# A change to a kernel

A Trainium2 kernel in raw Bass. Each change is traced through the code before it is run; then its result is given, and at the end why.

## The inputs

The reference program's inputs, by name, type and shape:

~~~text
L0_attn_a_x: float32 [16, 512, 256]
L0_attn_a_Wq: float32 [256, 256]
L0_attn_a_bq: float32 [256]
L0_attn_a_Wk: float32 [256, 256]
L0_attn_a_bk: float32 [256]
L0_attn_a_Wv: float32 [256, 256]
L0_attn_a_bv: float32 [256]
L0_attn_a_phase_bias: float32 [256]
L0_attn_b_hormone_vectors: float32 [2, 64]
L0_attn_b_norm_w: float32 [256]
L0_attn_b_in_proj_w: float32 [256, 1024]
L0_attn_b_conv_w: float32 [512, 4]
L0_attn_b_conv_b: float32 [512]
L0_attn_b_x_proj_w: float32 [512, 96]
L0_attn_b_dt_proj_w: float32 [64, 512]
L0_attn_b_dt_proj_b: float32 [512]
L0_attn_b_A_log: float32 [512, 16]
L0_attn_b_D: float32 [512]
L0_attn_b_out_proj_w: float32 [512, 256]
L0_ffn_expert_weights: float32 [2048, 2]
L0_ffn_expert_indices: int32 [2048, 2]
L0_ffn_w1_A: float32 [512, 256]
L0_ffn_w1_B: float32 [512, 1024]
L0_ffn_w2_A: float32 [512, 1024]
L0_ffn_w2_B: float32 [512, 256]
~~~

## The kernel

This version passes the check below. Parts that the changes do not touch are left out, as marked.

~~~python
import concourse.bass as bass
from concourse import mybir
from contextlib import ExitStack
import math
import numpy as np
F32 = mybir.dt.float32
I32 = mybir.dt.int32
F32R = mybir.dt.float32r
ALU = mybir.AluOpType
ACT = mybir.ActivationFunctionType
P = 128
EPS = 1e-5
class Step:
    def __init__(self, base, j, items):
        self.base, self.j, self.items = base, j, items
    def has(self, o):
        return not isinstance(self.base, int) or 0 <= 2 * self.base + self.j + o < self.items
    def reuses(self, o):
        return not isinstance(self.base, int) or 2 * self.base + self.j + o >= 2
    def item(self, o):
        return 2 * self.base + (self.j + o)
    def half(self, o):
        return (self.j + o) % 2
    def turn(self, o):
        return self.base + (self.j + o) // 2
def run_steps(eng, emit, items, ahead, after=0):
    for s in range(-ahead, 2):
        emit(Step(s // 2, s % 2, items))
    pairs = (items - ahead) // 2
    with eng.Fori(1, pairs) as i:
        emit(Step(i, 0, items))
        emit(Step(i, 1, items))
    for s in range(2 * pairs, items + after):
        emit(Step(s // 2, s % 2, items))
def attention(nc, x, wqkT, wvT, bqk, bv, phase, inv_wl, ident, x1):
    NB, S, D = x.shape
    TT, KT = S // P, D // P
    NF = 2 * KT
    MAGIC = 1.5 * 2.0 ** 23
    C1 = 6.28125
    C2 = 2.0 * math.pi - C1
    PI_IN = 3.1415925
    with ExitStack() as ctx:
        def sb(name, shape, dt=F32):
            return ctx.enter_context(nc.sbuf_tensor("a_" + name, shape, dt))
        def sem(name):
            return ctx.enter_context(nc.semaphore("a_" + name))
# ... lines 48 to 79 left out
        ps_t = [ctx.enter_context(nc.psum_tensor(f"a_ps_t{r}", [P, 512], F32)) for r in range(2)]
        ring = [ctx.enter_context(nc.psum_tensor(f"a_ring{r}", [P, 512], F32)) for r in range(2)]
        ps_s = [ctx.enter_context(nc.psum_tensor(f"a_ps_s{r}", [P, 512], F32)) for r in range(2)]
        ps_o = [ctx.enter_context(nc.psum_tensor(f"a_ps_o{r}", [P, 512], F32)) for r in range(2)]
# ... lines 84 to 109 left out
        stored = [sem(f"stored{h}") for h in range(2)]
        def rows(t, b):
            return t[bass.ds(b, 1), :, :].rearrange("a (t p) d -> p (a t) d", p=P)
        block = ctx.enter_context(nc.Block())
        @block.sync
        def _(sp):
# ... lines 116 to 122 left out
            def emit(st):
                if st.has(3):
                    h, n = st.half(3), st.turn(3)
                    if st.reuses(3):
                        sp.wait_ge(xn_ready, TT * (st.item(3) - 1))
                    sp.dma_start(xin[h][:, :, :], rows(x, st.item(3))).then_inc(xin_loaded[h], 16)
                if st.has(0):
                    h, n = st.half(0), st.turn(0)
                    if st.reuses(0):
                        sp.wait_ge(out_free[1], 2 * (st.item(0) - 1))
                    sp.dma_start(xres[h][:, :, :], rows(x, st.item(0))).then_inc(xres_loaded[h], 16)
                    for r in range(2):
                        sp.wait_ge(out_free[r], 2 * st.item(0) + 2)
                    sp.dma_start(rows(x1, st.item(0)), xout[h][:, :, :]).then_inc(stored[h], 16)
            run_steps(sp, emit, NB, 3)
            for h in range(2):
                sp.wait_ge(stored[h], 16 * (NB // 2))
        @block.gpsimd
        def _(pool):
            nc.gpsimd.memset(neg_half[:, :], -0.5).then_inc(consts_set, 1)
            pool.wait_ge(consts_set, 1)
            def emit(st):
                if st.has(3):
                    h = st.half(3)
                    pool.wait_ge(var_done, st.item(3) + 1)
                    nc.gpsimd.tensor_tensor(rstd[h][:, :], var_eps[h][:, :], neg_half[:, :],
                                            ALU.pow).then_inc(rstd_done, 1)
                if st.has(1):
                    h, b = st.half(1), st.item(1)
                    pool.wait_ge(trig_high, 2 * b + 1)
                    nc.gpsimd.tensor_tensor(trig_lo[h][:, 0:NF, :], trig[:, 0:NF, :],
                                            trig_hi[h][:, 0:NF, :].bitcast(F32), ALU.subtract).then_inc(sin_low, 1)
            run_steps(pool, emit, NB, 3)
        @block.vector
        def _(dve):
# ... lines 158 to 168 left out
            def emit(st):
# ... lines 170 to 228 left out
                if st.has(0):
                    h, n, b = st.half(0), st.turn(0), st.item(0)
                    dve.wait_ge(xres_loaded[h], 16 * (n + 1))
                    if st.reuses(0):
                        dve.wait_ge(stored[h], 16 * n)
                    for t in range(TT):
                        r = t % 2
# ... lines 236 to 293 left out
        def _(pe):
            pe.wait_ge(w_loaded, 7 * 16)
            pe.wait_ge(w_split, 1)
            def take(st, use):
                r = use % 2
                pe.wait_ge(ring_free[r], 3 * st.item(1) + use // 2)
                return r
            def emit(st):
                if st.has(1):
# ... lines 303 to 312 left out
                    for v in range(2):
                        r = take(st, NF + v)
                        for u in range(2):
                            t = 2 * v + u
                            for i, (wp, xp, k) in enumerate(parts):
                                ins = nc.tensor.matmul(ring[r][:, u * D:(u + 1) * D],
                                                       xp[:, k, t * P:(t + 1) * P], wp[:, k, 2 * D:3 * D],
                                                       start=(i == 0), stop=(i == len(parts) - 1))
                        ins.then_inc(ring_full[r], 1)
                if st.has(0):
# ... lines 323 to 328 left out
                    for t in range(TT):
                        if t >= 2:
                            pe.wait_ge(probs_ready, TT * b + t - 1)
                        for i, (keys, queries, f) in enumerate(steps):
                            ins = nc.tensor.matmul(ps_s[t % 2][:, :], keys[:, KT + f, t * P:(t + 1) * P],
                                                   queries[:, f, :], start=(i == 0), stop=(i == len(steps) - 1))
                        ins.then_inc(sim_full, 1)
                if st.has(2):
# ... lines 337 to 358 left out
AXIS = mybir.AxisListType
ROUTE = {}
def expert_ffn(nc, tag, x, weights, indices, experts, w1aT, w1b, w2aT, w2b, ident):
    D = x.shape[2]
    TOK, TOPK = weights.shape
    ER, FF = w1b.shape
    E = experts.shape[1]
    R = ER // E
    TS = 256
    HS = TS // P
    NT, KT, FT = TOK // P, D // P, FF // P
    NC = TOPK * NT
    MT = (TOK * TOPK + E * (TS - 1)) // TS
    NH = MT * HS
    QF = FT // 2
    MAGIC = 1.5 * 2.0 ** 23
    XR = 4
    YG = 4
    xf = x.rearrange("b s d -> (b s) d")
    first = "slots" not in ROUTE
    if first:
        ROUTE["slots"] = nc.dram_tensor("r_slots", [P, NH], I32, kind="Internal").ap()
        ROUTE["places"] = nc.dram_tensor("r_places", [P, NC], I32, kind="Internal").ap()
        ROUTE["owner"] = nc.dram_tensor("r_owner", [1, MT], I32, kind="Internal").ap()
    held = []
    y_rows = nc.dram_tensor(tag + "y_rows", [MT * TS, D], F32, kind="Internal").ap()
    with ExitStack() as ctx:
        def sb(name, shape, dt=F32):
            return ctx.enter_context(nc.sbuf_tensor(tag + name, shape, dt))
        def sem(name):
            held.append(nc.alloc_semaphore(tag + name))
            return held[-1]
        def psum(name, shape):
            return ctx.enter_context(nc.psum_tensor(tag + name, shape, F32))
# ... lines 393 to 424 left out
        weighed, added = sem("weighed"), sem("added")
        stored = sem("stored")
        def load_weights(sp):
            for k in range(KT):
                for half in range(2):
                    sp.dma_start(w_1a[:, k, :, half, :],
                                 w1aT[k * P:(k + 1) * P, :].rearrange("p (e r) -> p e r", r=R)).then_inc(w_loaded, 16)
            for half in range(2):
                sp.dma_start(w_1b[half * R:(half + 1) * R, :, :], w1b.rearrange("(e r) f -> r e f", r=R))\
                    .then_inc(up_loaded, 16)
            sp.dma_start(w_2a[:, :, :], w2aT.rearrange("(q p) e -> p q e", p=P)).then_inc(down_loaded, 16)
            for half in range(2):
                sp.dma_start(w_2b[half * R:(half + 1) * R, :, :], w2b.rearrange("(e r) d -> r e d", r=R))\
                    .then_inc(down_loaded, 16)
        if first:
            with ExitStack() as one:
                r_step, r_pairs, r_list, r_stored = (sem(n) for n in ("r_step", "r_pairs", "r_list", "r_stored"))
                def rt(name, shape, dt=F32):
                    return one.enter_context(nc.sbuf_tensor(tag + "r_" + name, shape, dt))
# ... lines 444 to 467 left out
                def _(sp):
                    sp.dma_start(g_i[:, :, :], indices.rearrange("(t p) k -> p t k", p=P)).then_inc(r_loaded, 16)
                    sp.dma_start(ex_sb[:, :], experts).then_inc(r_loaded, 16)
                    sp.dma_start(id_sb[:, :], ident).then_inc(r_loaded, 16)
                    load_weights(sp)
                    sp.wait_ge(r_list, 3)
                    sp.dma_start(ROUTE["slots"], slots[:, :]).then_inc(r_stored, 16)
                    sp.dma_start(ROUTE["places"], places[:, :]).then_inc(r_stored, 16)
                    sp.dma_start(ROUTE["owner"], owner[:, :]).then_inc(r_stored, 16)
                    sp.wait_ge(r_stored, 48)
# ... lines 478 to 603 left out
        def _(sp):
# ... lines 605 to 617 left out
            for t in range(NT):
                sp.wait_ge(added, t + 1)
                sp.dma_start(xf[t * P:(t + 1) * P, :], x_all[:, t, :]).then_inc(stored, 16)
            sp.wait_ge(stored, 16 * NT)
        @block.gpsimd
        def _(pool):
            def fetch(j):
                if j >= XR:
                    pool.wait_ge(xn_ready, j - XR + 1)
                for h in range(HS):
                    n = HS * j + h
                    nc.gpsimd.indirect_dma_start(xg[j % XR][:, h, :], None, xf,
                                                 bass.IndirectOffsetOnAxis(slots[:, n:n + 1], 0))\
                        .then_inc(x_got[j % XR], 16)
            def power(j):
                r = j % 2
                pool.wait_ge(eps_added, j + 1)
                if j >= 2:
                    pool.wait_ge(xn_ready, j - 1)
                nc.gpsimd.tensor_tensor(rstd[r][:, :], var_eps[r][:, :], neg_half[:, :], ALU.pow).then_inc(rstd_done, 1)
            def stage(j):
                e = pool.value_load(owner[0:1, j:j + 1], min_val=0, max_val=E - 1)
                if j >= 2:
                    pool.wait_ge(a_full, j - 1)
                nc.gpsimd.tensor_copy(s_1a[j % 2][:, :, :],
                                      w_1a[:, :, bass.ds(e, 1), :, :].rearrange("p k a h r -> p k (a h r)"))\
                    .then_inc(s_ranked, 1)
                if j >= 2:
                    pool.wait_ge(down_done, 2 * j - 2)
                nc.gpsimd.tensor_copy(s_2a[j % 2][:, :, :], w_2a[:, :, bass.ds(e * R, R)]).then_inc(s_downed, 1)
# ... lines 648 to 673 left out
        def _(dve):
# ... lines 675 to 688 left out
            def normalise(j):
                r = j % 2
                dve.wait_ge(rstd_done, j + 1)
                if j >= 2:
                    dve.wait_ge(xT_full, j - 1)
                for h in range(HS):
                    ins = nc.vector.tensor_scalar(xn[r][:, h, :], xg[j % XR][:, h, :], mv[r][:, h, 0:1],
                                                  rstd[r][:, h:h + 1], ALU.subtract, ALU.mult)
                ins.then_inc(xn_ready, 1)
            def turned(j):
                dve.wait_ge(xT_full, j + 1)
                if j >= 2:
                    dve.wait_ge(a_full, j - 1)
                nc.vector.tensor_copy(xT[j % 2][:, :, :], ps_t[:, :, :]).then_inc(xT_ready, 1)
            def low(j):
                dve.wait_ge(a_high, j + 1)
                half = a_split[j % 2][R:P, :]
                nc.vector.tensor_tensor(half, ps_a[R:P, j % 2, :], half.bitcast(F32), ALU.subtract)\
                    .then_inc(a_ready, 1)
            def ranks_out(j):
                dve.wait_ge(down_done, 2 * j + 2)
                if j >= 2:
                    dve.wait_ge(y_full, j - 1)
                nc.vector.tensor_copy(c_sb[j % 2][:, :], ps_c[:, j % 2, :]).then_inc(c_ready, 1)
            def split(j):
                e = dve.value_load(owner[0:1, j:j + 1], min_val=0, max_val=E - 1)
                dve.wait_ge(s_high, j + 1)
                if j >= 2:
                    dve.wait_ge(up_done, 2 * j - 2)
                nc.vector.tensor_tensor(s_lo[j % 2][:, :], w_1b[:, bass.ds(e, 1), :].rearrange("p a f -> p (a f)"),
                                        s_hi[j % 2][:, :].bitcast(F32), ALU.subtract).then_inc(s_split, 1)
# ... lines 720 to 742 left out
            for t in range(NT):
                dve.wait_ge(y_got[t // YG], 16 * TOPK * YG)
                for k in range(TOPK):
                    if k:
                        dve.wait_ge(weighed, t + 1)
                    nc.vector.scalar_tensor_tensor(out=x_all[:, t, :], in0=y_back[:, k * NT + t, :],
                                                   scalar=g_w[:, t, k:k + 1], in1=x_all[:, t, :], op0=ALU.mult,
                                                   op1=ALU.add).then_inc(added if k else weighed, 1)
        @block.scalar
        def _(act):
            def high(j):
                act.wait_ge(a_full, j + 1)
                if j >= 2:
                    act.wait_ge(up_done, 2 * j - 2)
                nc.scalar.activation(a_split[j % 2][:, :], ps_a[:, j % 2, :], ACT.Copy).then_inc(a_high, 1)
            def bend(j, q):
                act.wait_ge(up_done, 2 * j + q + 1)
                if j:
                    act.wait_ge(down_done, 2 * j + q - 1)
                nc.scalar.activation(hid[q][:, :, :], ps_up[q][:, :, :], ACT.Gelu).then_inc(gelu_done, 1)
            def y_out(j):
                act.wait_ge(y_full, j + 1)
                if j >= 2:
                    act.wait_ge(y_stored[j % 2], 16 * (j // 2))
                nc.scalar.activation(y_sb[j % 2][:, :, :], ps_y[:, :, :], ACT.Copy).then_inc(y_ready, 1)
            def split(j):
                e = act.value_load(owner[0:1, j:j + 1], min_val=0, max_val=E - 1)
                if j >= 2:
                    act.wait_ge(up_done, 2 * j - 2)
                nc.scalar.activation(s_hi[j % 2][:, :], w_1b[:, bass.ds(e, 1), :].rearrange("p a f -> p (a f)"),
                                     ACT.Copy).then_inc(s_high, 1)
# ... lines 774 to 793 left out
            def turn(j):
                pe.wait_ge(xn_ready, j + 1)
                if j:
                    pe.wait_ge(xT_ready, j)
                for k in range(KT):
                    for h in range(HS):
                        ins = nc.tensor.transpose(ps_t[:, k, h * P:(h + 1) * P], xn[j % 2][:, h, k * P:(k + 1) * P],
                                                  id_sb[:, :])
                ins.then_inc(xT_full, 1)
            def ranks(j):
                pe.wait_ge(s_ranked, j + 1)
                pe.wait_ge(xT_ready, j + 1)
                if j >= 2:
                    pe.wait_ge(a_ready, j - 1)
                for k in range(KT):
                    ins = nc.tensor.matmul(ps_a[:, j % 2, :],
                                           s_1a[j % 2][:, k, :],
                                           xT[j % 2][:, k, :], start=(k == 0), stop=(k == KT - 1))
                ins.then_inc(a_full, 1)
# ... lines 813 to 838 left out
            def back(j):
                e = pe.value_load(owner[0:1, j:j + 1], min_val=0, max_val=E - 1)
                pe.wait_ge(c_ready, j + 1)
                if j:
                    pe.wait_ge(y_ready, j)
                for h in range(HS):
                    ins = nc.tensor.matmul(ps_y[:, h, :], c_sb[j % 2][:, h * P:(h + 1) * P],
                                           w_2b[:, bass.ds(e, 1), :].rearrange("p a d -> p (a d)"),
                                           start=True, stop=True)
                ins.then_inc(y_full, 1)
# ... lines 849 to 867 left out
def mamba(nc, x_in, out, w_in, conv_w, conv_b, norm_w, w_x, w_dt, b_dt, a_log, d_skip, w_out,
          pick_bc, sum_n, ident):
    NB, S, D = x_in.shape
    DI = w_out.shape[0]
    K = conv_w.shape[2]
    R = w_dt.shape[0]
    RX = w_x.shape[1]
    N = (RX - R) // 2
    TT, KT, CT = S // P, D // P, DI // P
    CH, Q = 32, P // 32
    G = N // Q
    NP = N // 2
    UN = CT * NP
    PAD = K - 1
    RING = 4
    SR = 2
    TURNS = {
        0: [("T", 0, 1), ("T", 1, 1)],
        1: [("DT", 3, 0), ("U", 0, 1)],
        2: [("U", 1, 1)],
        3: [("Y", 3, -1), ("V", 0, 1)],
        4: [("V", 1, 1)],
        5: [("U", 2, 1), ("O", 0, -1)],
        6: [("U", 3, 1), ("O", 1, -1), ("DU", 3, 0)],
        7: [("V", 2, 1)],
        8: [("V", 3, 1)],
        9: [("Z", 0, 1)],
        10: [("Z", 1, 1)],
        11: [("Y", 0, 0), ("X", 0, 1)],
        12: [("Z", 2, 1)],
        13: [("Z", 3, 1)],
        14: [("B", 0, 1)],
        15: [("DT", 0, 1)],
        18: [("DT", 1, 1)],
        19: [("Y", 1, 0)],
        20: [("DU", 0, 1)],
        22: [("DT", 2, 1)],
        24: [("DU", 1, 1)],
        27: [("Y", 2, 0)],
        28: [("DU", 2, 1)],
    }
    order = [turn for i in sorted(TURNS) for turn in TURNS[i]]
    BANK = {(kind, k): n % 2 for n, (kind, k, _) in enumerate(order)}
    BEFORE = {(kind, k): order[n - 2] if n >= 2 else (*order[n - 2][:2], order[n - 2][2] - 1)
              for n, (kind, k, _) in enumerate(order)}
    assert len(order) % 2 == 0
    with ExitStack() as ctx:
        def sb(name, shape, dt=F32):
            return ctx.enter_context(nc.sbuf_tensor("m_" + name, shape, dt))
        def sem(name):
            return ctx.enter_context(nc.semaphore("m_" + name))
        def psum(name, shape):
            return ctx.enter_context(nc.psum_tensor("m_" + name, shape, F32))
# ... lines 921 to 934 left out
        xin = sb("xin", [P, TT, D])
        xw = sb("xw", [P, TT, D])
        stats = sb("stats", [P, TT, 6])
        mv = sb("mv", [P, TT, 2])
# ... lines 939 to 954 left out
        u_sb = [sb(f"u{h}", [P, CT, S]) for h in range(2)]
        z_sb = [sb(f"z{h}", [P, CT, S]) for h in range(2)]
        bdiag = sb("bdiag", [P, NP // 2, 2 * TT, P])
        duB = sb("duB", [P, SR, 2, TT, P])
# ... lines 959 to 967 left out
        c_rows = nc.dram_tensor("m_c_rows", [N, S], F32, kind="Internal").ap()
# ... lines 969 to 983 left out
        v_full, u_ready = sem("v_full"), sem("u_ready")
        z_full, z_ready = sem("z_full"), sem("z_ready")
        x_full, xd_ready = sem("x_full"), sem("xd_ready")
        b_full, bt_ready, bt_put = sem("b_full"), sem("bt_ready"), sem("bt_put")
        dt_full, dt_part = sem("dt_full"), sem("dt_part")
        du_full, duT_ready = sem("du_full"), sem("duT_ready")
        y_full, gated = sem("y_full"), sem("gated")
        o_full, o_added = sem("o_full"), sem("o_added")
        skipped = sem("skipped")
        sp_abs, sp_exp, sp_sum, sp_log, sp_back = (sem(n) for n in ("sp_abs", "sp_exp", "sp_sum", "sp_log", "sp_back"))
# ... lines 994 to 1005 left out
        res_back = sem("res_back")
        stored = sem("stored")
        NW = 12 + DI // CH
        OVER = {"T": (hT_ready, KT), "U": (up_ready, CT), "V": (u_ready, CT), "Z": (z_ready, CT),
                "X": (xd_ready, 1), "B": (bt_ready, 1), "DT": (dt_part, CT), "DU": (duT_ready, CT),
                "Y": (gated, CT), "O": (o_added, 2)}
        def rows(t, b):
            return t[bass.ds(b, 1), :, :].rearrange("a (t p) d -> p (a t) d", p=P)
        def f_bank(kind, k):
            return ps_f[BANK[kind, k]]
        block = ctx.enter_context(nc.Block())
        @block.sync
        def _(sp):
# ... lines 1019 to 1032 left out
            def count(v):
                return v if isinstance(v, int) else sp.snap(v)
            def c_pair(st, o, n):
                b = st.item(o)
                if st.has(o - 1):
                    sp.wait_ge(weighed, UN * b - NP + n + 1)
                sp.dma_start(c_all[:, n, :, :], c_rows[2 * n:2 * n + 2, :].partition_broadcast(P))\
                    .then_inc(c_loaded[n], 16)
            def emit(st):
                if st.has(0):
                    c_pair(st, 0, NP - 2)
                if st.has(-1):
                    b = st.item(-1)
                    if st.has(1):
                        sp.wait_ge(res_stored, 16 * b + 48)
                    sp.dma_start(xw[:, :, :], rows(out, b)).then_inc(res_back, 16)
                if st.has(0):
                    c_pair(st, 0, NP - 1)
                if st.has(2):
                    b = st.item(2)
                    if st.has(1):
                        sp.wait_ge(t_full, KT * b)
                    sp.dma_start(xin[:, :, :], rows(x_in, b)).then_inc(xin_loaded, 16)
                if st.has(-1):
                    b = st.item(-1)
                    sp.wait_ge(o_added, 2 * b + 2)
                    sp.dma_start(rows(out, b), xw[:, :, :]).then_inc(stored, 16)
                if st.has(1):
                    b = st.item(1)
                    sp.wait_ge(xd_ready, b + 1)
                    for q in range(Q):
                        sp.dma_start(c_rows[G * q:G * q + G, :], xd[bass.ds(R + N + q, G, step=Q), :])\
                            .then_inc(c_stored, 16)
                if st.has(2):
                    b = st.item(2)
                    sp.wait_ge(res_made, b + 1)
                    sp.dma_start(rows(out, b), xw[:, :, :]).then_inc(res_stored, 16)
                if st.has(1):
                    b = st.item(1)
                    drained = count(UN * b - NP + 1) if st.has(0) else 0
                    sp.wait_ge(c_stored, 16 * Q * (b + 1))
                    if st.has(0):
                        sp.wait_ge(weighed, drained)
                    for n in range(NP - 2):
                        c_pair(st, 1, n)
            run_steps(sp, emit, NB, 2, 1)
            sp.wait_ge(stored, 16 * NB)
        @block.gpsimd
        def _(pool):
            pool.wait_ge(consts_set, 3)
            def norm(st):
                b = st.item(2)
                pool.wait_ge(mv_done, b + 1)
                if st.has(1):
                    pool.wait_ge(xh_ready, TT * b)
                nc.gpsimd.tensor_tensor(rrms[:, :], mv[:, :, 1], eps[:, :], ALU.add).then_inc(norm_step, 1)
                nc.gpsimd.tensor_tensor(res_shift[:, :], mv[:, :, 0], minus[:, :], ALU.mult).then_inc(norm_step, 1)
                pool.wait_ge(norm_step, 7 * b + 2)
                nc.gpsimd.tensor_tensor(rstd[:, :], rrms[:, :], neg_half[:, :], ALU.pow).then_inc(norm_step, 1)
                pool.wait_ge(norm_step, 7 * b + 3)
                nc.gpsimd.tensor_tensor(rrms[:, :], rstd[:, :], rstd[:, :], ALU.mult).then_inc(norm_step, 1)
                nc.gpsimd.tensor_tensor(res_scale[:, :], rstd[:, :], minus[:, :], ALU.subtract).then_inc(norm_ready, 1)
                nc.gpsimd.tensor_tensor(res_shift[:, :], res_shift[:, :], rstd[:, :], ALU.mult).then_inc(norm_ready, 1)
                pool.wait_ge(norm_step, 7 * b + 4)
                nc.gpsimd.tensor_tensor(rrms[:, :], rrms[:, :], mv[:, :, 1], ALU.mult).then_inc(norm_step, 1)
                pool.wait_ge(norm_step, 7 * b + 5)
                nc.gpsimd.tensor_tensor(rrms[:, :], rrms[:, :], eps[:, :], ALU.add).then_inc(norm_step, 1)
                pool.wait_ge(norm_step, 7 * b + 6)
                nc.gpsimd.tensor_tensor(rrms[:, :], rrms[:, :], neg_half[:, :], ALU.pow).then_inc(norm_step, 1)
                pool.wait_ge(norm_step, 7 * b + 7)
                pool.wait_ge(norm_ready, 4 * b + 2)
                nc.gpsimd.tensor_tensor(h_scale[:, :], rstd[:, :], rrms[:, :], ALU.mult).then_inc(norm_ready, 1)
                nc.gpsimd.tensor_tensor(h_shift[:, :], res_shift[:, :], rrms[:, :], ALU.mult).then_inc(norm_ready, 1)
            def finish_dt(st, o, k):
                h, b = st.half(o), st.item(o)
                n = CT * b + k
                pool.wait_ge(sp_log, n + 1)
                pool.wait_ge(sp_back, n + 1)
                nc.gpsimd.tensor_tensor(sp_l[:, :], sp_l[:, :], sp_a[:, :], ALU.subtract).then_inc(sp_fix, 1)
                pool.wait_ge(sp_fix, n + 1)
                pool.wait_ge(dt_part, n + 1)
                nc.gpsimd.tensor_tensor(dt_sb[:, k, :], dt_sb[:, k, :], sp_l[:, :], ALU.add).then_inc(dt_ready, 1)
                pool.wait_ge(dt_ready, n + 1)
                if k >= 2 or st.has(o - 1):
                    pool.wait_ge(du_full, n - 1)
                nc.gpsimd.tensor_tensor(du_sb[:, k % 2, :], dt_sb[:, k, :], u_sb[h][:, k, :],
                                        ALU.mult).then_inc(du_ready, 1)
            def emit(st):
                for i in range(UN):
                    if st.has(0):
                        b, n = st.item(0), i % NP
                        pool.wait_ge(scanned, UN * b + i + 1)
                        if i < NP:
                            pool.wait_ge(c_loaded[n], 16 * (b + 1))
                        s = state[:, i % RING, :, :]
                        nc.gpsimd.tensor_tensor(s, s, c_all[:, n, :, :], ALU.mult).then_inc(weighed, 1)
                    if i == 3 and st.has(0):
                        finish_dt(st, 0, 3)
                    if i in (17, 20, 24) and st.has(1):
                        finish_dt(st, 1, (17, 20, 24).index(i))
                    if i == 15 and st.has(2):
                        norm(st)
            run_steps(pool, emit, NB, 2, 1)
        @block.vector
        def _(dve):
            dve.wait_ge(w_loaded, 16 * (9 + CT + Q * (DI // CH)))
            nc.vector.memset(neg_half[:, :], -0.5).then_inc(consts_set, 1)
            nc.vector.memset(minus[:, :], -1.0).then_inc(consts_set, 1)
            nc.vector.memset(eps[:, :], EPS).then_inc(consts_set, 1)
# ... lines 1142 to 1152 left out
            nc.vector.tensor_scalar(aneg[:, :, :], aneg[:, :, :], -1.0, None, ALU.mult).then_inc(a_neg, 1)
            def dt_relu(st, o, k):
                b = st.item(o)
                n = CT * b + k
                dve.wait_ge(sp_exp, n + 1)
                if st.has(o - 1):
                    dve.wait_ge(decay_ready, UN * b - UN + NP * (k + 1))
                nc.vector.scalar_tensor_tensor(out=dt_sb[:, k, :], in0=f_bank("DT", k)[:, :], scalar=0.0,
                                               in1=sp_e[:, :], op0=ALU.max, op1=ALU.add).then_inc(dt_part, 1)
            def y_read(st, o, c):
                b = st.item(o)
                dve.wait_ge(summed, UN * b + NP * (c + 1))
                if c or st.has(o - 1):
                    dve.wait_ge(y_full, CT * b + c)
                nc.vector.tensor_copy(y_sb[:, :, :], ps_y[:, :, :]).then_inc(y_out, 1)
            def gate(st, o, c):
                h, b = st.half(o), st.item(o)
                n = CT * b + c
                f = f_bank("Y", c)
                dve.wait_ge(y_full, n + 1)
                nc.vector.scalar_tensor_tensor(out=f[:, :], in0=u_sb[h][:, c, :], scalar=dsk[:, c:c + 1],
                                               in1=f[:, :], op0=ALU.mult, op1=ALU.add).then_inc(skipped, 1)
                dve.wait_ge(skipped, n + 1)
                dve.wait_ge(z_ready, n + 1)
                nc.vector.tensor_tensor(z_sb[h][:, c, :], f[:, :], z_sb[h][:, c, :], ALU.mult).then_inc(gated, 1)
            def scale(st, o, i):
                h, b = st.half(o), st.item(o)
                c, n, r = i // NP, i % NP, i // 2 % SR
                if n == 0:
                    dve.wait_ge(duT_ready, CT * b + c + 1)
                if i == 0:
                    dve.wait_ge(bt_put, b + 1)
                if i >= 2 * SR or st.has(o - 1):
                    dve.wait_ge(drive_full, UN * b + i - 2 * SR + 1)
                nc.vector.tensor_tensor(duB[:, r, :, :, :], duT[:, c, :, :].unsqueeze(1).to_broadcast([P, 2, TT, P]),
                                        ps_bt[h][:, 2 * n:2 * n + 2, :].unsqueeze(3).to_broadcast([P, 2, TT, P]),
                                        ALU.mult).then_inc(scaled, 1)
            def diagonal(st, o, n):
                h, b = st.half(o), st.item(o)
                dve.wait_ge(bt_ready, b + 1)
                if st.has(o - 1):
                    dve.wait_ge(drive_full, UN * b - NP + n + 1)
                nc.vector.tensor_tensor(bdiag[:, n // 2, :, :], ps_i[:, 0:P].unsqueeze(1).to_broadcast([P, 2 * TT, P]),
                                        bt[h][:, 2 * n:2 * n + 2, :].rearrange("p n t -> p (n t)").unsqueeze(2)
                                        .to_broadcast([P, 2 * TT, P]), ALU.mult).then_inc(b_ready, 1)
            def emit(st):
                for i in range(UN):
# ... lines 1200 to 1215 left out
                        y_read(st, -1, 3)
                    if i in (9, 17, 25) and st.has(0):
                        y_read(st, 0, (i - 9) // 8)
                    if i == 0 and st.has(0):
                        diagonal(st, 0, NP - 1)
                    if i == 2 and st.has(0):
                        dt_relu(st, 0, 3)
                    if i == 4 and st.has(-1):
                        gate(st, -1, 3)
                    if i in (6, 7) and st.has(-1):
                        b, v = st.item(-1), i - 6
                        dve.wait_ge(res_back, 16 * (b + 1))
                        dve.wait_ge(o_full, 2 * b + v + 1)
                        nc.vector.tensor_tensor(xw[:, 2 * v:2 * v + 2, :], xw[:, 2 * v:2 * v + 2, :],
                                                f_bank("O", v)[:, :].rearrange("p (t d) -> p t d", d=D),
                                                ALU.add).then_inc(o_added, 1)
                    if i in (12, 20, 28) and st.has(0):
                        gate(st, 0, (i - 12) // 8)
                    if i == 14 and st.has(2):
                        b = st.item(2)
                        dve.wait_ge(xin_loaded, 16 * (b + 1))
                        if st.has(1):
                            dve.wait_ge(norm_ready, 4 * b)
                        for t in range(TT):
                            nc.vector.bn_stats(stats[:, t, :], xin[:, t, :])
                        dve.drain()
                        for t in range(TT):
                            ins = nc.vector.bn_aggr(mv[:, t, :], stats[:, t, :])
                        ins.then_inc(mv_done, 1)
                    if i in (17, 20, 24) and st.has(1):
                        dt_relu(st, 1, (17, 20, 24).index(i))
                    if i == 25 and st.has(1):
                        dve.wait_ge(bt_ready, st.item(1) + 1)
                        nc.vector.tensor_copy(ps_bt[st.half(1)], bt[st.half(1)][:, :, :]).then_inc(bt_put, 1)
                    if i in (26, 28, 30) and st.has(1):
                        diagonal(st, 1, i - 25)
            run_steps(dve, emit, NB, 2, 1)
        @block.scalar
        def _(act):
            act.wait_ge(w_loaded, 16 * (9 + CT + Q * (DI // CH)))
# ... lines 1256 to 1259 left out
            def decays(st, o, i):
                b = st.item(o)
                c, r = i // NP, i % RING
                if i % NP == 0:
                    act.wait_ge(dt_ready, CT * b + c + 1)
                if i >= RING or st.has(o - 1):
                    act.wait_ge(scanned, UN * b + i - RING + 1)
                for j in range(2):
                    n = 2 * (i % NP) + j
                    ins = nc.scalar.activation(decay[:, r, j, 1:S], dt_sb[:, c, 1:S], ACT.Exp,
                                               scale=aneg[:, c, n:n + 1])
                ins.then_inc(decay_ready, 1)
            def softplus(st, o, k):
                b = st.item(o)
                n = CT * b + k
                f = f_bank("DT", k)
                act.wait_ge(dt_full, n + 1)
                if k or st.has(o - 1):
                    act.wait_ge(dt_ready, n)
                nc.scalar.activation(sp_a[:, :], f[:, :], ACT.Abs).then_inc(sp_abs, 1)
                act.wait_ge(sp_abs, n + 1)
                nc.scalar.activation(sp_e[:, :], sp_a[:, :], ACT.Exp, scale=-1.0).then_inc(sp_exp, 1)
                act.wait_ge(sp_exp, n + 1)
                nc.scalar.activation(sp_a[:, :], sp_e[:, :], ACT.Identity, bias=1.0).then_inc(sp_sum, 1)
                act.wait_ge(sp_sum, n + 1)
                nc.scalar.activation(sp_l[:, :], sp_a[:, :], ACT.Ln).then_inc(sp_log, 1)
                nc.scalar.preload_act_table_set("exp_and_others")
                nc.scalar.activation(sp_a[:, :], sp_a[:, :], ACT.Identity, bias=-1.0).then_inc(sp_back, 1)
            def to_duT(st, o, c):
                b = st.item(o)
                act.wait_ge(du_full, CT * b + c + 1)
                if st.has(o - 1):
                    act.wait_ge(drive_full, UN * b - UN + NP * (c + 1))
                nc.scalar.activation(duT[:, c, :, :].rearrange("p t d -> p (t d)"), f_bank("DU", c)[:, :],
                                     ACT.Copy).then_inc(duT_ready, 1)
            def silu(st, dst, kind, full, done, pair):
                h, b = st.half(1), st.item(1)
                for c in pair:
                    act.wait_ge(full, CT * b + c + 1)
                    if st.reuses(1) and kind == "V":
                        act.wait_ge(gated, CT * (b - 2) + c + 1)
                    if st.reuses(1) and kind == "Z" and c == pair[0]:
                        act.wait_ge(o_full, 2 * (b - 1))
                    bias = cb[:, c:c + 1] if kind == "V" else 0.0
                    nc.scalar.activation(dst[h][:, c, :], f_bank(kind, c)[:, :], ACT.Silu,
                                         bias=bias).then_inc(done, 1)
                nc.scalar.preload_act_table_set("exp_and_others")
            def emit(st):
                for i in range(UN):
# ... lines 1309 to 1312 left out
                    if i == 0 and st.has(1):
                        h, b = st.half(1), st.item(1)
                        for k in range(KT):
                            act.wait_ge(t_full, KT * b + k + 1)
                            if k == 0 and st.has(0):
                                act.wait_ge(z_full, CT * b)
                            nc.scalar.activation(hT[:, k, :], f_bank("T", k)[:, :], ACT.Copy,
                                                 scale=nw[:, k:k + 1]).then_inc(hT_ready, 1)
                    if i == 1 and st.has(0):
                        softplus(st, 0, 3)
                    if i in (1, 2, 5, 6) and st.has(1):
                        b, c = st.item(1), (1, 2, 5, 6).index(i)
                        act.wait_ge(u_full, CT * b + c + 1)
                        if c >= 2:
                            act.wait_ge(v_full, CT * b + c - 1)
                        elif st.has(0):
                            act.wait_ge(v_full, CT * (b - 1) + c + 3)
                        nc.scalar.activation(up[:, c % 2, PAD:PAD + S], f_bank("U", c)[:, :],
                                             ACT.Copy).then_inc(up_ready, 1)
                    if i in (4, 8) and st.has(1):
                        silu(st, u_sb, "V", v_full, u_ready, (0, 1) if i == 4 else (2, 3))
                    if i in (10, 13) and st.has(1):
                        silu(st, z_sb, "Z", z_full, z_ready, (0, 1) if i == 10 else (2, 3))
                    if i == 6 and st.has(0):
                        to_duT(st, 0, 3)
                    if i == 11 and st.has(1):
                        b = st.item(1)
                        act.wait_ge(x_full, b + 1)
                        if st.has(0):
                            act.wait_ge(c_stored, 16 * Q * b)
                            act.wait_ge(weighed, UN * b - UN + NP)
                            act.wait_ge(dt_full, CT * b)
                        nc.scalar.activation(xd[0:RX, :], f_bank("X", 0)[0:RX, :], ACT.Copy).then_inc(xd_ready, 1)
                    if i == 14 and st.has(1):
                        b = st.item(1)
                        act.wait_ge(b_full, b + 1)
                        if st.reuses(1):
                            act.wait_ge(b_ready, NP // 2 * (b - 1))
                            act.wait_ge(scaled, UN // 2 * (b - 1))
                        f = f_bank("B", 0)[:, 0:TT * RX].rearrange("p (t r) -> p r t", r=RX)[:, R:R + N, :]
                        f = f.rearrange("p (g q) t -> p q g t", q=Q)
                        nc.scalar.activation(bt[st.half(1)][:, :, :].rearrange("p (q g) t -> p q g t", q=Q), f,
                                             ACT.Copy).then_inc(bt_ready, 1)
                    if i in (16, 19, 23) and st.has(1):
                        softplus(st, 1, (16, 19, 23).index(i))
                    if i in (21, 25, 29) and st.has(1):
                        to_duT(st, 1, (i - 21) // 4)
                    if i == 17 and st.has(2):
                        b = st.item(2)
                        act.wait_ge(norm_ready, 4 * (b + 1))
                        if st.has(-1):
                            act.wait_ge(stored, 16 * (b - 2))
                        if st.has(1):
                            act.wait_ge(res_stored, 16 * b)
                        for t in range(TT):
                            ins = nc.scalar.activation(xw[:, t, :], xin[:, t, :], ACT.Identity,
                                                       scale=res_scale[:, t:t + 1], bias=res_shift[:, t:t + 1])
                        ins.then_inc(res_made, 1)
                    if i == 19 and st.has(2):
                        for t in range(TT):
                            nc.scalar.activation(xin[:, t, :], xin[:, t, :], ACT.Identity,
                                                 scale=h_scale[:, t:t + 1], bias=h_shift[:, t:t + 1])\
                                .then_inc(xh_ready, 1)
            run_steps(act, emit, NB, 2, 1)
        @block.tensor
        def _(pe):
            pe.wait_ge(w_loaded, 16 * (9 + CT + Q * (DI // CH)))
            pe.wait_ge(set_up, 4 + CT * K)
            def take(st, kind, k):
                before, j, o = BEFORE[kind, k]
                if st.has(o):
                    over, per = OVER[before]
                    pe.wait_ge(over, per * st.item(o) + j + 1)
                return f_bank(kind, k)
            def project_in(st, o, kind, c, e, full):
                f = take(st, kind, c)
                pe.wait_ge(hT_ready, KT * (st.item(o) + 1))
                for k in range(KT):
                    ins = nc.tensor.matmul(f[:, :], win[:, k, e * P:(e + 1) * P], hT[:, k, :],
                                           start=(k == 0), stop=(k == KT - 1))
                ins.then_inc(full, 1)
            def turn(st, kind, k, o):
# ... lines 1395 to 1399 left out
                if kind == "Z":
                    project_in(st, o, "Z", k, CT + k, z_full)
                if kind == "T":
                    f = take(st, kind, k)
# ... lines 1404 to 1421 left out
                if kind == "B":
# ... lines 1423 to 1427 left out
                    ins.then_inc(b_full, 1)
                if kind == "DT":
                    f = take(st, kind, k)
                    pe.wait_ge(xd_ready, b + 1)
                    nc.tensor.matmul(f[:, :], wdt[:, k * P:(k + 1) * P], xd[:, :], start=True,
                                     stop=True).then_inc(dt_full, 1)
                if kind == "DU":
                    f = take(st, kind, k)
                    pe.wait_ge(du_ready, CT * b + k + 1)
# ... lines 1437 to 1446 left out
                if kind == "O":
                    f = take(st, kind, k)
                    pe.wait_ge(gated, CT * (b + 1))
                    for v in range(2):
                        t = 2 * k + v
                        for c in range(CT):
                            ins = nc.tensor.matmul(f[:, v * D:(v + 1) * D], z_sb[h][:, c, t * P:(t + 1) * P],
                                                   wout[:, c, :], start=(c == 0), stop=(c == CT - 1))
                    ins.then_inc(o_full, 1)
            def drive(st, o, i):
# ... lines 1457 to 1466 left out
                for j in range(2):
                    for t in range(TT):
                        drive_t = ps_d[i % 2][:, j, t * P:(t + 1) * P]
                        if n % 2 == 0:
                            ins = nc.tensor.transpose(drive_t, duB[:, i // 2 % SR, j, t, :], id_sb[:, :])
                        else:
                            ins = nc.tensor.matmul(drive_t, duT[:, c, t, :], bdiag[:, n // 2, TT * j + t, :],
                                                   start=True, stop=True)
                ins.then_inc(drive_full, 1)
            def add_up(st, o, i):
                b = st.item(o)
                c, n = i // NP, i % NP
                pe.wait_ge(weighed, UN * b + i + 1)
                if n == 0 and (c or st.has(o - 1)):
                    pe.wait_ge(y_out, CT * b + c)
                for j in range(2):
                    for t in range(TT):
                        ins = nc.tensor.matmul(ps_y[:, t, :], state[:, i % RING, j, t * P:(t + 1) * P], id_sb[:, :],
                                               start=(n == 0 and j == 0 and t == 0), stop=(n == NP - 1 and j == 1),
                                               is_transpose=True, skip_group_check=True)
                ins.then_inc(summed, 1)
            def emit(st):
                for i in range(UN):
                    if i < UN - 1 and st.has(0):
                        drive(st, 0, i + 1)
                    if i == UN - 1 and st.has(1):
                        drive(st, 1, 0)
                    if i >= 2 and st.has(0):
                        add_up(st, 0, i - 2)
                    if i < 2 and st.has(-1):
                        add_up(st, -1, UN + i - 2)
                    for kind, k, o in TURNS.get(i, ()):
                        turn(st, kind, k, o)
            run_steps(pe, emit, NB, 2, 1)
def _transposed(a):
    return np.swapaxes(a, -1, -2)
def _columns(v):
    return v.reshape(-1, P).T
def kernel(**inputs):
# ... lines 1506 to 1508 left out
    NB, S, D = x.shape
    a = {k[len("L0_attn_a_"):]: v for k, v in inputs.items() if k.startswith("L0_attn_a_")}
    m = {k[len("L0_attn_b_"):]: v for k, v in inputs.items() if k.startswith("L0_attn_b_")}
    f = {k[len("L0_ffn_"):]: v for k, v in inputs.items() if k.startswith("L0_ffn_")}
    wave = np.arange(1, D + 1, dtype=np.float32) * np.float32(2.0 * math.pi / D)
    inv = (np.float32(1.0) / (wave + np.float32(1e-8))).astype(np.float32)
    DI, N = m["A_log"].shape
    R, CH, E = m["dt_proj_w"].shape[0], 32, 8
    Q = P // CH
    G = N // Q
# ... lines 1519 to 1522 left out
    lay = {
# ... lines 1524 to 1531 left out
        "experts": np.tile(np.arange(E, dtype=np.float32), (P, 1)),
# ... lines 1533 to 1553 left out
    for name, v in lay.items():
        arrays[name] = np.ascontiguousarray(v)
        ap[name] = nc.dram_tensor(name, v.shape, mybir.dt.from_np(v.dtype), kind="ExternalInput").ap()
    out = nc.dram_tensor("out", x.shape, F32, kind="ExternalOutput").ap()
    x1 = nc.dram_tensor("x1", x.shape, F32, kind="Internal").ap()
# ... lines 1559 to 1568 left out
~~~

## The check

Each version is built for the chip and then run in the instruction-level simulator with its race detector on. The run must end, and the outputs must be finite and agree with the reference within bounds. A version can fail by a data race, a semaphore race, a deadlock, NaN or inf, wrong values, a read of memory that it has not written, or a refusal by the build. The simulator fills memory that was never written with NaN and refuses most reads of bytes that still belong to an earlier tile.

## Change 1, to the kernel above

~~~diff
--- before.py
+++ after.py
@@ -887,28 +887,31 @@
         2: [("U", 1, 1)],
         3: [("Y", 3, -1), ("V", 0, 1)],
         4: [("V", 1, 1)],
-        5: [("U", 2, 1), ("O", 0, -1)],
-        6: [("U", 3, 1), ("O", 1, -1), ("DU", 3, 0)],
+        5: [("U", 2, 1)],
+        6: [("U", 3, 1), ("DU", 3, 0)],
         7: [("V", 2, 1)],
         8: [("V", 3, 1)],
-        9: [("Z", 0, 1)],
-        10: [("Z", 1, 1)],
-        11: [("Y", 0, 0), ("X", 0, 1)],
-        12: [("Z", 2, 1)],
-        13: [("Z", 3, 1)],
-        14: [("B", 0, 1)],
-        15: [("DT", 0, 1)],
-        18: [("DT", 1, 1)],
+        10: [("X", 0, 1)],
+        11: [("Y", 0, 0), ("O", 0, -1)],
+        12: [("B", 0, 1)],
+        13: [("DT", 0, 1)],
+        14: [("O", 1, -1)],
+        17: [("DT", 1, 1)],
+        18: [("DU", 0, 1)],
         19: [("Y", 1, 0)],
-        20: [("DU", 0, 1)],
+        20: [("Z", 0, 1)],
+        21: [("Z", 1, 1)],
         22: [("DT", 2, 1)],
-        24: [("DU", 1, 1)],
+        23: [("DU", 1, 1)],
+        25: [("Z", 2, 1)],
+        26: [("Z", 3, 1)],
         27: [("Y", 2, 0)],
         28: [("DU", 2, 1)],
     }
     order = [turn for i in sorted(TURNS) for turn in TURNS[i]]
     BANK = {(kind, k): n % 2 for n, (kind, k, _) in enumerate(order)}
-    BEFORE = {(kind, k): order[n - 2] if n >= 2 else (*order[n - 2][:2], order[n - 2][2] - 1)
+    BEFORE = {(kind, k): [order[m] if m >= 0 else (*order[m][:2], order[m][2] - 1)
+                          for m in range(n - 2, n - len(order), -2)]
               for n, (kind, k, _) in enumerate(order)}
     assert len(order) % 2 == 0
     with ExitStack() as ctx:
@@ -1053,16 +1056,16 @@
                     if st.has(1):
                         sp.wait_ge(t_full, KT * b)
                     sp.dma_start(xin[:, :, :], rows(x_in, b)).then_inc(xin_loaded, 16)
-                if st.has(-1):
-                    b = st.item(-1)
-                    sp.wait_ge(o_added, 2 * b + 2)
-                    sp.dma_start(rows(out, b), xw[:, :, :]).then_inc(stored, 16)
                 if st.has(1):
                     b = st.item(1)
                     sp.wait_ge(xd_ready, b + 1)
                     for q in range(Q):
                         sp.dma_start(c_rows[G * q:G * q + G, :], xd[bass.ds(R + N + q, G, step=Q), :])\
                             .then_inc(c_stored, 16)
+                if st.has(-1):
+                    b = st.item(-1)
+                    sp.wait_ge(o_added, 2 * b + 2)
+                    sp.dma_start(rows(out, b), xw[:, :, :]).then_inc(stored, 16)
                 if st.has(2):
                     b = st.item(2)
                     sp.wait_ge(res_made, b + 1)
@@ -1128,8 +1131,8 @@
                         nc.gpsimd.tensor_tensor(s, s, c_all[:, n, :, :], ALU.mult).then_inc(weighed, 1)
                     if i == 3 and st.has(0):
                         finish_dt(st, 0, 3)
-                    if i in (17, 20, 24) and st.has(1):
-                        finish_dt(st, 1, (17, 20, 24).index(i))
+                    if i in (15, 19, 24) and st.has(1):
+                        finish_dt(st, 1, (15, 19, 24).index(i))
                     if i == 15 and st.has(2):
                         norm(st)
             run_steps(pool, emit, NB, 2, 1)
@@ -1222,8 +1225,8 @@
                         dt_relu(st, 0, 3)
                     if i == 4 and st.has(-1):
                         gate(st, -1, 3)
-                    if i in (6, 7) and st.has(-1):
-                        b, v = st.item(-1), i - 6
+                    if i in (12, 15) and st.has(-1):
+                        b, v = st.item(-1), (i - 12) // 3
                         dve.wait_ge(res_back, 16 * (b + 1))
                         dve.wait_ge(o_full, 2 * b + v + 1)
                         nc.vector.tensor_tensor(xw[:, 2 * v:2 * v + 2, :], xw[:, 2 * v:2 * v + 2, :],
@@ -1242,8 +1245,8 @@
                         for t in range(TT):
                             ins = nc.vector.bn_aggr(mv[:, t, :], stats[:, t, :])
                         ins.then_inc(mv_done, 1)
-                    if i in (17, 20, 24) and st.has(1):
-                        dt_relu(st, 1, (17, 20, 24).index(i))
+                    if i in (15, 19, 24) and st.has(1):
+                        dt_relu(st, 1, (15, 19, 24).index(i))
                     if i == 25 and st.has(1):
                         dve.wait_ge(bt_ready, st.item(1) + 1)
                         nc.vector.tensor_copy(ps_bt[st.half(1)], bt[st.half(1)][:, :, :]).then_inc(bt_put, 1)
@@ -1331,8 +1334,8 @@
                                              ACT.Copy).then_inc(up_ready, 1)
                     if i in (4, 8) and st.has(1):
                         silu(st, u_sb, "V", v_full, u_ready, (0, 1) if i == 4 else (2, 3))
-                    if i in (10, 13) and st.has(1):
-                        silu(st, z_sb, "Z", z_full, z_ready, (0, 1) if i == 10 else (2, 3))
+                    if i in (21, 26) and st.has(1):
+                        silu(st, z_sb, "Z", z_full, z_ready, (0, 1) if i == 21 else (2, 3))
                     if i == 6 and st.has(0):
                         to_duT(st, 0, 3)
                     if i == 11 and st.has(1):
@@ -1343,7 +1346,7 @@
                             act.wait_ge(weighed, UN * b - UN + NP)
                             act.wait_ge(dt_full, CT * b)
                         nc.scalar.activation(xd[0:RX, :], f_bank("X", 0)[0:RX, :], ACT.Copy).then_inc(xd_ready, 1)
-                    if i == 14 and st.has(1):
+                    if i == 12 and st.has(1):
                         b = st.item(1)
                         act.wait_ge(b_full, b + 1)
                         if st.reuses(1):
@@ -1353,11 +1356,11 @@
                         f = f.rearrange("p (g q) t -> p q g t", q=Q)
                         nc.scalar.activation(bt[st.half(1)][:, :, :].rearrange("p (q g) t -> p q g t", q=Q), f,
                                              ACT.Copy).then_inc(bt_ready, 1)
-                    if i in (16, 19, 23) and st.has(1):
-                        softplus(st, 1, (16, 19, 23).index(i))
-                    if i in (21, 25, 29) and st.has(1):
-                        to_duT(st, 1, (i - 21) // 4)
-                    if i == 17 and st.has(2):
+                    if i in (14, 18, 23) and st.has(1):
+                        softplus(st, 1, (14, 18, 23).index(i))
+                    if i in (19, 24, 29) and st.has(1):
+                        to_duT(st, 1, (i - 19) // 5)
+                    if i == 20 and st.has(2):
                         b = st.item(2)
                         act.wait_ge(norm_ready, 4 * (b + 1))
                         if st.has(-1):
@@ -1368,7 +1371,7 @@
                             ins = nc.scalar.activation(xw[:, t, :], xin[:, t, :], ACT.Identity,
                                                        scale=res_scale[:, t:t + 1], bias=res_shift[:, t:t + 1])
                         ins.then_inc(res_made, 1)
-                    if i == 19 and st.has(2):
+                    if i == 22 and st.has(2):
                         for t in range(TT):
                             nc.scalar.activation(xin[:, t, :], xin[:, t, :], ACT.Identity,
                                                  scale=h_scale[:, t:t + 1], bias=h_shift[:, t:t + 1])\
@@ -1379,10 +1382,11 @@
             pe.wait_ge(w_loaded, 16 * (9 + CT + Q * (DI // CH)))
             pe.wait_ge(set_up, 4 + CT * K)
             def take(st, kind, k):
-                before, j, o = BEFORE[kind, k]
-                if st.has(o):
-                    over, per = OVER[before]
-                    pe.wait_ge(over, per * st.item(o) + j + 1)
+                for before, j, o in BEFORE[kind, k]:
+                    if st.has(o):
+                        over, per = OVER[before]
+                        pe.wait_ge(over, per * st.item(o) + j + 1)
+                        break
                 return f_bank(kind, k)
             def project_in(st, o, kind, c, e, full):
                 f = take(st, kind, c)
~~~

### Trace

1. Hunks in order.
 - `TURNS`: X, B, DT0, DT1, DU0 and DU1 move earlier. Z moves to 20, 21, 25, 26. O moves to 11 and 14. `BANK` and `BEFORE` are derived from it.
 - `BEFORE`: one predecessor becomes a list over the same-parity turns.
 - sync: the `stored` DMA of `xw` goes after the `c_rows` stores.
 - gpsimd: `finish_dt` at 15, 19, 24.
 - vector: O adds at 12 and 15; `dt_relu` at 15, 19, 24.
 - scalar: Z silu at 21, 26; B copy at 12; `softplus` at 14, 18, 23; `to_duT` at 19, 24, 29; `res_made` at 20; `xh_ready` at 22.
 - tensor: `take` waits on the first listed predecessor that exists.
 No tile, shape or semaphore is added.

2. New order with indices: T0 0, T1 1, DT3 2, U0 3, U1 4, Y3 5, V0 6, V1 7, U2 8, U3 9, DU3 10, V2 11, V3 12, X 13, Y0 14, O0 15, B 16, DT0 17, O1 18, DT1 19, DU0 20, Y1 21, Z0 22, Z1 23, DT2 24, DU1 25, Z2 26, Z3 27, Y2 28, DU2 29. That is 30, even, so the parity carries across the step boundary and the assert holds. All 30 old turns are present once.

3. Can `order[m]` with negative m go out of range? For n=0, m runs -2 to -28; for n=5, 3 to -23. Both lie inside 30 entries, and the offset drops by one there. In the Fori body `has` is always true, so only the first predecessor is used. The only wrapped ones are T0 (Y2 at -1) and T1 (DU2 at 0). With i >= 1, item(-1) >= 1, so the values are valid.

4. Does the nearest existing predecessor cover older writers of the bank? Each writer waits for its own predecessor's evacuation before writing, and its evacuation follows its write, so the chain is transitive. DT has two readers, `sp_abs` on scalar and `dt_part` on vector, but `dt_relu` waits `sp_exp`, after `sp_abs`. One `dt_part` wait covers both.

5. Prologue s=0 (item(1)=1, item(0)=0, no item(-1)). T0: Y2 at -1 is absent, so Z2 at 0 is taken: `z_ready` 3. DT0: O0 is absent, so X. DU0: O1 is absent, so B. All are real last writers of their banks.

6. Tail, item(0)=NB-1. Y0 skips V3 and finds DU3. O0 skips X, V2, U3, V1 and finds Y3. O1 finds Y0. Y1 skips DT1 and DT0 and finds O0. Y2 skips to O1. Last step, item(-1)=NB-1: Y3 skips U0, T1 and the wrapped DU2, Z3, DU1, Z1, and reaches Y1 at -1 (m=-9, inside the range). O0 finds Y3. O1 reaches Y2 at m=-2. No bank is written over unread data.

7. Deadlock in a middle step? The waits of the turns from V1 on, by unit index i:
 - V1 (4): Y3 gate, vector 4. U2 (5), U3 (6): silu at 4. DU3 (6): U2 copy at 5. V2 (7): U3 copy, placed before `to_duT` at 6. V3 (8): `to_duT` at 6.
 - X (10): V2 silu, 8. Y0 (11): V3, 8. O0 (11): `xd_ready`, scalar 11, which needs X at 10.
 - B (12): Y0 gate, vector 12. That gate follows the O add, which needs O0 from tensor 11. Satisfied before B.
 - DT0 (13): O0 add, vector 12. O1 (14): `bt_ready`, scalar 12. DT1 (17): `dt_part`, vector 15, from softplus 14, from DT0 at 13.
 - DU0 (18): O1 add, vector 15, which needs O1 at 14; and `du_ready` from gpsimd 15.
 - Y1 (19): DT1 `dt_part`, vector 19, from softplus 18, whose `dt_ready` wait is met by gpsimd 15.

8. Second half:
 - Z0 (20): `to_duT` 19. Z1 (21): Y1 gate, vector 20. DT2 (22): Z0 silu 21. DU1 (23): Z1 silu 21, and gpsimd 19.
 - Z2 (25): DT2 `dt_part`, vector 24, softplus 23. Z3 (26): `to_duT` 24. Y2 (27) and DU2 (28): silu 26. Next T0: gate 28; T1: `to_duT` 29.
 All edges point backward, or to the same i after `drive` and `add_up` have been issued. The heads of `drive` and of the vector and scalar loops are left out; nothing printed closes a cycle.

9. Do the indices stay right? `(i - 12) // 3` gives 0, 1. `(i - 19) // 5` gives 0, 1, 2. The tuples of gpsimd and vector agree, and softplus leads them at 14, 18, 23.

10. Is `dt_sb[k]` overwritten too early? `dt_relu` waits `decay_ready` for item b-1 through chunk k: 8, 16, 24 units. Those are decays no later than indices 7, 15, 23, before vector 15, 19, 24. Safe and reachable. `duT[c]` is covered by `drive_full`; `du_sb[k % 2]` by `du_full` n-1, met by DU3 at 6 for k=1 and DU0 at 18 for k=2.

11. Is `z_sb[h]` overwritten before O of item(-1) reads it? The silu waits `o_full` 2*(b-1), both O turns of item b-2 = item(-1). They sit at 11 and 14, the silu at 21: ordered and reachable. `hT` for the next item waits `z_full` CT*b, and Z is still its last reader. `gate(0)` reads the other half, made one step earlier.

12. `bt` at 12: the waits on `b_ready` and `scaled` cover item b-2. `xd` waits `c_stored`, `weighed` and `dt_full` as before; the last DT reader of the old item is DT3 at 1.

13. `xw`: the load of item(-1) waits for `res_stored` of item(1); the adds wait `res_back`; the store waits `o_added` 2b+2; scalar 20 waits `stored` 16*(b-2), items through b-3 = item(-1). Sync first waits `xd_ready` (scalar 11), then `o_added` (vector 15), then `res_made` (scalar 20). Scalar 20 needs that store, `norm_ready` and `res_stored`, all of which come earlier, so no cycle arises.

14. Does moving the store past the `c_rows` writes open a race? At the tail, without item(1), the next `xw` load follows the `xw` store with no wait. That is a write after a read on one queue. The Trainium skill's DMA page says that when a later descriptor completes, an earlier one on that engine's queue has finished reading, and that earlier writes are not so guaranteed. Here the earlier DMA only reads `xw`. Both DMAs have the same shapes on both sides, so they split over the same engines. The page's wording covers completion, not every instant, so a small doubt remains. The move newly affects only the step with item(1)=NB-1, where the later `c_stored` wait used to come after the store; the following pair is already adjacent. DRAM `out` rows differ between items.

15. `xin`: bn at 14 waits `xin_loaded`; gpsimd norm at 15 waits `mv_done` and the previous `xh_ready`; scalar 20 waits `norm_ready` 4(b+1). T of the next step comes after 22. The `xin` load waits `t_full`. Closed.

16. Weighing: no fault is found. The riskiest access is a turn writing a bank whose immediate predecessor is absent at the ends; `for before, j, o in BEFORE[kind, k]` with `break` closes it. Residual risk lies in the left-out parts and the tail `xw` pair. The forecast is a pass.

Verdict before the run: it passes the check (chance of passing: 87 in 100).

### Result

The version passed the check. It also gave the right result on a Trainium2 chip.

## Why change 1 passed

A near version failed with a data race:

~~~text
PsumBankConflict: PSUM bank conflict (core 0): PE WRITE(m_ps_f1) and the earlier DVE READ(m_ps_f1) both use PSUM bank 7, partitions 0-31, and nothing orders them: the earlier instruction is DVE instruction #900 and engine PE is only synchronized with DVE instructions through #899.
[cut]
~~~

From that version to this one:

~~~diff
--- before.py
+++ after.py
@@ -911,5 +911,6 @@
     order = [turn for i in sorted(TURNS) for turn in TURNS[i]]
     BANK = {(kind, k): n % 2 for n, (kind, k, _) in enumerate(order)}
-    BEFORE = {(kind, k): order[n - 2] if n >= 2 else (*order[n - 2][:2], order[n - 2][2] - 1)
+    BEFORE = {(kind, k): [order[m] if m >= 0 else (*order[m][:2], order[m][2] - 1)
+                          for m in range(n - 2, n - len(order), -2)]
               for n, (kind, k, _) in enumerate(order)}
     assert len(order) % 2 == 0
@@ -1382,8 +1383,9 @@
             pe.wait_ge(set_up, 4 + CT * K)
             def take(st, kind, k):
-                before, j, o = BEFORE[kind, k]
-                if st.has(o):
-                    over, per = OVER[before]
-                    pe.wait_ge(over, per * st.item(o) + j + 1)
+                for before, j, o in BEFORE[kind, k]:
+                    if st.has(o):
+                        over, per = OVER[before]
+                        pe.wait_ge(over, per * st.item(o) + j + 1)
+                        break
                 return f_bank(kind, k)
             def project_in(st, o, kind, c, e, full):
~~~

The weak place is a turn whose immediate same-bank predecessor belongs to an item that does not exist. At `s=-1`, `item(1)` is 0 and `item(0)` is absent. Z1 (order index 23, bank 1) has predecessor Y1 at offset 0, so the near version's single `if st.has(o)` waits for nothing. The real previous writer of `ps_f[1]` is DT1. Scalar reads it in `softplus`, then vector in `dt_relu`. PE's DU0 wait reaches only the k=0 `du_ready`, and DU1's comes after Z1. So no printed wait orders PE's write after vector's k=1 read.

That fits the message: PE WRITE on `m_ps_f1`, earlier DVE READ, synchronised one instruction short. The message does not name the turns, so this pair is likely rather than stated.

The passing version's list goes on from Y1 to DT1, which exists, and waits `dt_part >= 4*0+1+1 = 2`. `dt_relu` waits `sp_exp`, so scalar's read is covered too. The original table had V3 before Z1, at the same offset. Its DT2 did skip an absent Y1, but DU0's `du_ready` wait already covered DT0's vector read.

The deciding rule comes from the message and the PSUM page: two engines on one bank and quadrant must be ordered.

The trace in hindsight. The forecast was right. Step 4's chain argument and step 16's line, `for before, j, o in BEFORE[kind, k]` with `break`, decide it. One detail of step 14 is wrong: the `c_stored` wait still comes after the `xw` store in sync's code. What changed is that the `c_rows` DMAs it waits for are now issued before that store. Step 5 ran `s=0` only; the step `s=-1`, where Z1 must skip Y1 and find DT1, was never traced, though the same line closes it. Steps 7 and 8 rest partly on left-out heads of `drive` and of the engine loops; the pass settles the deadlock doubt. Step 14's tail `xw` store and reload raised no race in the simulator, and the chip gave the right result, which does not prove that order on every chip run.

To carry over. When turns that rotate over shared PSUM banks are reordered in a software pipeline, find each turn's nearest predecessor that really exists in every prologue and tail step, and check that PE waits for all its readers.
